# A change to a kernel

A Trainium2 kernel in raw Bass. Each change is traced through the code before it is run; then its result is given, and at the end why.

## The inputs

From the reference program:

~~~python
kernel_name = 'mk_decoder_postln_d1_seqx_r4_f02ba1'
~~~

The reference program's inputs, by name, type and shape:

~~~text
x: float32 [16, 256, 256]
ctx_1024: float32 [16, 256, 256]
itok_BxSx2_0_63: int32 [16, 256, 2]
L0_attn_qkv_weight: float32 [768, 256]
L0_attn_proj_weight: float32 [256, 256]
L0_attn_proj_bias: float32 [256]
L0_xattn_Wq: float32 [256, 256]
L0_xattn_Wk: float32 [256, 256]
L0_xattn_Wv: float32 [256, 256]
L0_xattn_Wo: float32 [256, 256]
L0_xattn_bo: float32 [256]
L0_ffn_U1: float32 [256, 64]
L0_ffn_V1: float32 [64, 1024]
L0_ffn_b1: float32 [1024]
L0_ffn_U2: float32 [1024, 64]
L0_ffn_V2: float32 [64, 256]
L0_ffn_b2: float32 [256]
~~~

## The kernel

This version passes the check below. Parts that the changes do not touch are left out, as marked.

~~~python
from contextlib import ExitStack
import numpy as np
import concourse.bass as bass
from concourse import mybir
F32 = mybir.dt.float32
F32R = mybir.dt.float32r
F16 = mybir.dt.float16
I32 = mybir.dt.int32
U32 = mybir.dt.uint32
ALU = mybir.AluOpType
ACT = mybir.ActivationFunctionType
AX = mybir.AxisListType
P = 128
B, T, C = 16, 256, 256
TT = T // P
CC = C // P
H1, D1 = 32, 8
G1 = P // D1
H2, D2 = 16, 16
PR = 2 * D2
TR = P // 2
SR = PR + D2
NB = 3
HEADS = [8 * c + 2 * e + 4 * s + f for c in range(CC) for e in range(2) for s in range(2) for f in range(2)]
NQ = 8
HC = 4
HP = 32
VW = P + G1
R, F = 64, 1024
FB = 512
NFB = B * T // FB
NF = F // P
SCALE = float(D2) ** -0.5
LN_EPS = 1e-5
DEN_EPS = 1e-15
MAX_UNIT = 256.0
MAX_CLAMP = 1.6e7
MAGIC = 1.5 * 2.0 ** 23
TWO_PI = 2 * np.pi
PI_A = 6.28125
PI_B = float(np.float32(np.float32((TWO_PI - PI_A) * 2 ** 20).round() / 2 ** 20))
PI_C = float(np.float32(TWO_PI - PI_A - PI_B))
HALF_PI = float(np.float32(np.pi / 2))
PI_LOW = 3.1415925
def wait(eng, sem, value):
    if not isinstance(value, int) or value > 0:
        eng.wait_ge(sem, value)
def build(nc, a):
    ctx = ExitStack()
    with ctx:
        def sb(name, shape, dt=F32):
            return ctx.enter_context(nc.sbuf_tensor(name, shape, dt))
        def pb(name, shape, dt=F32):
            return ctx.enter_context(nc.psum_tensor(name, shape, dt))
        def sem(name):
            return ctx.enter_context(nc.semaphore(name))
        def parts(name, shape):
            return sb(name + "_h", shape, F32R), sb(name + "_l", shape, F32R)
# ... lines 59 to 99 left out
        rden1 = sb("rden1", [P, TT, CC, G1])
        lin_tm = sb("lin_tm", [P, TT, C])
        lin_fm = parts("lin_fm", [P, CC, T])
        y1 = sb("y1", [P, TT, C])
# ... lines 104 to 120 left out
        k_blk = [sb(f"k_blk{i}", [P, HC, 2, T], F16) for i in range(NB)]
        v_aug = [sb(f"v_aug{i}", [P, TT, H2, HP]) for i in range(NB)]
        nmax = sb("nmax", [P, TT, 2, NQ])
        nmax_c = sb("nmax_c", [P, TT, 2, NQ])
        shift16 = sb("shift16", [P, TT, P], F16)
        o_tok = sb("o_tok", [P, H2 // HC, T // HP, HP])
        stage_v1 = o_tok[:].rearrange("p q b r -> p (q b r)")
        rden2 = sb("rden2", [P, H2 // HC, T // HP])
        att_fm = parts("att_fm", [P, CC, T])
        att_raw = sb("att_raw", [P, CC, T])
# ... lines 131 to 149 left out
        SC = [pb(f"SC{i}", [P, HC, T]) for i in range(2)]
        FR = [pb(f"FR{i}", [P, 512]) for i in range(2)]
        BK = [pb(f"BK{i}", [P, 512]) for i in range(2)]
# ... lines 153 to 189 left out
        s_pvc_ev, s_pvd_ev = sem("s_pvc_ev"), sem("s_pvd_ev")
        s_att_ev, s_attt_ev, s_wo_ev, s_x2t_ev, s_p_ev = map(
            sem, ("s_att_ev", "s_attt_ev", "s_wo_ev", "s_x2t_ev", "s_p_ev"))
        s_gelu, s_qf_ev, s_y3 = map(sem, ("s_gelu", "s_qf_ev", "s_y3"))
        s_q_part, s_k_part = sem("s_q_part"), sem("s_k_part")
# ... lines 195 to 197 left out
        s_shift_part, s_shift = sem("s_shift_part"), sem("s_shift")
        s_rden2 = sem("s_rden2")
        s_st1, s_mv1, s_ve1 = sem("s_st1"), sem("s_mv1"), sem("s_ve1")
        s_st2, s_mv2, s_ve2 = sem("s_st2"), sem("s_mv2"), sem("s_ve2")
# ... lines 202 to 206 left out
        def wait_apart(eng, sem, value):
            wait(eng, sem, value)
            eng.sem_inc(s_apart, 1)
        N_W_REST = 5
        N_K_DMA, N_Q_DMA = 4, 2
        def on(i):
            return 0 <= i < B
        LAST = B - 1
        S1_GROUPS = (0, 2, 1, 3)
        def flat(ap):
            return ap.rearrange("p a b -> p (a b)")
        stages = (early[:, 12 * T:14 * T], x2b_flat[:, 0:2 * T], early[:, 14 * T:16 * T],
                  flat(x2_fm[:]), x2b_flat[:, 2 * T:4 * T], flat(x2_tm[:]))
        split = [(early[:, (8 + 2 * c) * T:(10 + 2 * c) * T], w_kv1[0][:, c], w_kv1[1][:, c]) for c in range(CC)]
        split += [(st, flat(tiles[0][:]), flat(tiles[1][:]))
                  for st, tiles in zip(stages, (w_q1, w_k2, w_v2, w_p1, w_q2, w_o2))]
        split += [(stage_v1, w_v1[0][:], w_v1[1][:]), (stage_d2, w_d2[0][:], w_d2[1][:])]
        N_STAGED = [16, 16, 16, 16, 16, 16, 16, 16, 32, 32]
        KV1, KV1_C1, Q1, K2, V2, P1, Q2, O2, V1, DD2 = range(10)
        N_DVE_LO = 6
        SA, SB = SC
# ... lines 228 to 231 left out
        def _(sp):
            def load_x_fm(m):
                wait(sp, s_xs, m - 1)
                sp.dma_start(x_fm[:, m % 2], a["x_fm"][m]).then_inc(s_x_fm[m % 2], 16)
            def load_x_tm(m):
                wait(sp, s_proj_ev, m - 1)
                sp.dma_start(x_tm[:, m % 2], a["x_tm"][m]).then_inc(s_x_tm[m % 2], 16)
            def load_c(m):
                wait(sp, s_cs, m - 1)
                sp.dma_start(c_fm[:, m % 2], a["c_fm"][m]).then_inc(s_c_fm[m % 2], 16)
            def place_k(n):
                sp.wait_ge(s_k_rope, n + 1)
                wait(sp, s_s2_mm, NQ * (n - 2))
                for e in range(2):
                    for s in range(2):
                        for f in range(2):
                            src, dst = PR * (e + 2 * s) + D2 * f, TR * s + D2 * f
                            sp.dma_start(
                                k_blk[n % NB][dst:dst + D2].rearrange("p (c e) f t -> p c e f t", e=2)[:, :, e, f],
                                k_rope[src:src + D2]).then_inc(s_k_placed[n % NB][e], 16)
            def place_q(n):
                sp.wait_ge(s_q_rope, n + 1)
                grp = q_grp[n % NB][:].rearrange("p (c e) t -> p e c t", e=2)
                for s in range(2):
                    src, dst = TR * s + PR, TR * s
                    sp.dma_start(grp[dst:dst + PR, 1], grp[src:src + PR, 0]).then_inc(s_q_placed[n % NB], 16)
            def stage_in(k, dst, name):
                sp.dma_start(dst, a[name]).then_inc(s_stage[k], 16)
            for c in range(2):
                sp.dma_start(pos[64 * c:64 * c + 64], a["pos"][c].unsqueeze(0).broadcast_to([4, B, T])
                             ).then_inc(s_pos, 16)
            load_x_fm(0)
# ... lines 264 to 290 left out
            def tables_in(lo, hi, done):
                for i, dst in enumerate((cos_t, sin_t)):
                    sp.dma_start(dst[:, lo:hi], a["rope"][i].rearrange("c h f n -> (c h f) n")[:, lo:hi].unsqueeze(0)
                                 .broadcast_to([8, D2, hi - lo])).then_inc(done, 16)
            def tables_of_pair(k):
                tables_in((2 * k + 2) * T, (2 * k + 4) * T, s_tab_in[k % 2])
            tables_in(0, 2 * T, s_tab_first)
            def keep(q):
                sp.wait_ge(s_x2b, q + 1)
                sp.dma_start(a["x2"][q], x2b[:, q % 2]).then_inc(s_x2_out[q % 2], 16)
            sp.dma_start(b_o2[:], a["b_o2"].unsqueeze(0).broadcast_to([P, C])).then_inc(s_b_o2, 16)
            load_x_fm(2)
            stage_in(O2, split[O2][0], "w_o2")
# ... lines 304 to 315 left out
            place_k(1)
            sp.dma_start(b_ff2[:], a["b_ff2"].unsqueeze(0).broadcast_to([P, C])).then_inc(s_b_ff2, 16)
            tables_of_pair(0)
            load_x_tm(3)
# ... lines 320 to 335 left out
            def fetch(i, h):
                sp.dma_start(x2_blk[:, h], a["x2"][bass.ds(2 * i + h, 1)].rearrange("o p t c -> (o p) t c")
                             ).then_inc(s_x2_in[h], 16)
            def ffn_block(i, more=True):
                for h in range(2):
                    if more:
                        sp.wait_ge(s_y3, 2 * i + h + 3)
                        fetch(i + 1, h)
                for h in range(2):
                    sp.wait_ge(s_y, 4 * i + 2 * h + 2)
                    sp.dma_start(a["out"][bass.ds(2 * i + h, 1)].rearrange("o p t c -> (o p) t c"),
                                 y_out[:, h]).then_inc(s_out[h], 16)
            sp.wait_ge(s_proj_ev, B)
            for h in range(2):
                sp.wait_ge(s_x2_out[h], 16)
                fetch(0, h)
            keep(LAST - 1)
            keep(LAST)
            for h in range(2):
                sp.wait_ge(s_x2_out[h], 16 * (B // 2))
# ... lines 356 to 361 left out
        def _(pool):
            def split_in(m, src, dst, loaded, used, s_hi, s_lo):
                pool.wait_ge(loaded[m % 2], 16 * (m // 2 + 1))
                for done, count in used:
                    wait(pool, done, count)
                hi, lo, x = flat(dst[0][:]), flat(dst[1][:]), flat(src[:, m % 2])
                pool.tensor_scalar(hi, x, 1.0, 0.0, ALU.mult, ALU.add).then_inc(s_hi, 1)
                pool.wait_ge(s_hi, m + 1)
                pool.tensor_tensor(lo, x, hi.bitcast(F32), ALU.subtract).then_inc(s_lo, 1)
            def split_x(m):
                split_in(m, x_fm, xs_fm, s_x_fm, ((s_kv1_mm, 2 * m), (s_q1_mm, m)), s_x_hi, s_xs)
            def split_c(m):
                split_in(m, c_fm, cs_fm, s_c_fm, ((s_v2_mm, m), (s_k2_mm, m)), s_c_hi, s_cs)
            def residual_bias(m):
                pool.wait_ge(s_x_tm[m % 2], 16 * (m // 2 + 1))
                if m == 0:
                    pool.wait_ge(s_b_p1, 16)
                pool.tensor_tensor(x_tm[:, m % 2], x_tm[:, m % 2], b_p1[:].unsqueeze(1).broadcast_to([P, TT, C]),
                                   ALU.add).then_inc(s_xb, 1)
            def rope_k(n):
                cos, sin = (t[:, n * T:(n + 1) * T].unsqueeze(1).broadcast_to([P, CC, T]) for t in (cos_t, sin_t))
                if n == 1:
                    pool.wait_ge(s_tab_first, 32)
                if n >= 2 and n % 2 == 0:
                    pool.wait_ge(s_tab_in[(n // 2 - 1) % 2], 32 * ((n // 2 - 1) // 2 + 1))
                pool.wait_ge(s_k2_ev, n + 1)
                pool.tensor_tensor(k_cos[:], k16[:], cos, ALU.mult).then_inc(s_k_part, 1)
                pool.wait_ge(s_k_rot, n + 1)
                pool.tensor_tensor(k_sin[:], k_rot[:], sin, ALU.mult).then_inc(s_k_part, 1)
                if n >= 1:
                    for e in range(2):
                        pool.wait_ge(s_k_placed[(n - 1) % NB][e], 16 * N_K_DMA * ((n - 1) // NB + 1))
                pool.wait_ge(s_k_part, 2 * n + 2)
                pool.tensor_tensor(k_rope[:], k_cos[:], k_sin[:], ALU.add).then_inc(s_k_rope, 1)
            def rope_q(n):
                cos, sin = (t[:, n * T:(n + 1) * T].unsqueeze(1).broadcast_to([P, CC, T]) for t in (cos_t, sin_t))
                pool.wait_ge(s_q2_ev, n + 1)
                pool.tensor_tensor(q_cos[:], q16[:], cos, ALU.mult).then_inc(s_q_part, 1)
                pool.wait_ge(s_q_rot, n + 1)
                pool.tensor_tensor(q_sin[:], rot[:], sin, ALU.mult).then_inc(s_q_part, 1)
                wait(pool, s_s2_mm, NQ * (n - 2))
                pool.wait_ge(s_q_part, 2 * n + 2)
                pool.tensor_tensor(q_grp[n % NB][:].rearrange("p (c e) t -> p e c t", e=2)[:, 0], q_cos[:], q_sin[:],
                                   ALU.add).then_inc(s_q_rope, 1)
            def att_lo(p):
                pool.wait_ge(s_att_hi, p + 1)
                pool.wait_ge(s_att_raw, p + 1)
                pool.tensor_tensor(flat(att_fm[1][:]), flat(att_raw[:]), flat(att_fm[0][:]).bitcast(F32), ALU.subtract
                                   ).then_inc(s_attt_ev, 1)
            def rstd1(n):
                if n == 0:
                    pool.wait_ge(s_half, 1)
                pool.wait_ge(s_ve1, 2 * n + 2)
                pool.tensor_tensor(rs1[:], ve1[:], minus_half[:], ALU.pow).then_inc(s_rs1, 1)
                pool.wait_ge(s_rs1, n + 1)
                pool.tensor_tensor(mr1[:], nm1[:], rs1[:], ALU.mult).then_inc(s_mr1, 1)
            def residual2(n):
                pool.wait_ge(s_x1, 2 * n + 2)
                if n == 0:
                    pool.wait_ge(s_b_o2, 16)
                wait(pool, s_wo_ev, n - 2)
                pool.tensor_tensor(x1b[:, n % NB], x1_tm[:], b_o2[:].unsqueeze(1).broadcast_to([P, TT, C]),
                                   ALU.add).then_inc(s_x1b, 1)
            def norm2(q):
                pool.wait_ge(s_ve2, 2 * q + 2)
                pool.tensor_tensor(rs2[:], ve2[:], minus_half[:], ALU.pow).then_inc(s_rs2, 1)
                pool.wait_ge(s_rs2, q + 1)
                wait(pool, s_x2t_mm, q)
                for t in range(TT):
                    pool.tensor_scalar(x2_tm[:, t], y2[:, t], nm2[:, t:t + 1], rs2[:, t:t + 1],
                                       ALU.add, ALU.mult).then_inc(s_x2, 1)
            def keep_x2(q):
                pool.wait_ge(s_x2, 2 * q + 2)
                if q == 0:
                    pool.wait_ge(s_b_ff2, 16)
                wait(pool, s_x2_out[q % 2], 16 * (q // 2))
                pool.tensor_tensor(x2b[:, q % 2], x2_tm[:],
                                   b_ff2[:].unsqueeze(1).broadcast_to([P, TT, C]), ALU.add).then_inc(s_x2b, 1)
            def step(b):
                n, m, p, q = b + 2, b + 3, b - 1, b - 2
                if on(q):
                    norm2(q)
                if on(n):
                    rstd1(n)
                if on(m + 1):
                    split_x(m + 1)
                if on(n):
                    rope_k(n)
                if on(p):
                    att_lo(p)
                if on(m):
                    residual_bias(m)
                if on(q):
                    keep_x2(q)
                if on(n):
                    rope_q(n)
                if on(n):
                    residual2(n)
                if on(m):
                    split_c(m)
            pool.memset(minus_half[:], -0.5).then_inc(s_half, 1)
            pool.memset(kv1_tm[:], 1.0).then_inc(s_ones, 1)
            for i in range(NB):
                pool.memset(k_blk[i][:].bitcast(F32), 0.0).then_inc(s_k_zeros, 1)
            for i in range(NB):
                pool.memset(v_aug[i][:], 1.0).then_inc(s_v_ones, 1)
            split_x(0)
            pool.wait_ge(s_w_lo, KV1_C1 + 1)
            split_c(0)
            def weights_lo(k, done):
                pool.wait_ge(s_w_hi, k + 1)
                src, hi, lo = split[k]
                pool.tensor_tensor(lo, src, hi.bitcast(F32), ALU.subtract).then_inc(done, 1)
            split_x(1)
            residual_bias(0)
            split_c(1)
            weights_lo(Q2, s_qo_lo)
            rstd1(0)
            split_x(2)
            residual2(0)
            residual_bias(1)
            pool.wait_ge(s_q_rope, 1)
            rope_k(1)
            split_c(2)
            rstd1(1)
            weights_lo(O2, s_qo_lo)
            split_x(3)
            residual2(1)
            weights_lo(V1, s_ff_lo)
            weights_lo(DD2, s_ff_lo)
            residual_bias(2)
            for b in range(B):
                step(b)
            norm2(LAST - 1)
            keep_x2(LAST - 1)
            att_lo(LAST)
            norm2(LAST)
            keep_x2(LAST)
            def norm3(i):
                for h in range(2):
                    pool.wait_ge(s_ve3, 4 * i + 2 * h + 2)
                    pool.tensor_tensor(rs3[:, h], ve3[:, h], minus_half[:], ALU.pow).then_inc(s_rs3, 1)
                    wait_apart(pool, s_rs3, 2 * i + h + 1)
                    if not isinstance(i, int) or i > 0:
                        wait_apart(pool, s_out[h], 16 * i)
                    for t in range(TT):
                        pool.tensor_scalar(y_out[:, h, t], y3[:, h, t], nm3[:, h, t:t + 1], rs3[:, h, t:t + 1],
                                           ALU.add, ALU.mult).then_inc(s_y, 1)
            norm3(0)
            with pool.Fori(1, NFB) as i:
                norm3(i)
        @block.scalar
        def _(act):
            act.dma_start(freq[:], a["freq"]).then_inc(s_pos, 16)
            act.dma_start(c_fm[:, 0], a["c_fm"][0]).then_inc(s_c_fm[0], 16)
            for k, name in ((K2, "w_k2"), (V2, "w_v2")):
                act.dma_start(split[k][0], a[name]).then_inc(s_stage[k], 16)
            act.dma_start(ident16[:], a["ident16"]).then_inc(s_w_rest, 16)
            act.dma_start(b_p1[:], a["b_p1"].unsqueeze(0).broadcast_to([P, C])).then_inc(s_b_p1, 16)
            def weights_hi(k):
                act.wait_ge(s_stage[k], N_STAGED[k])
                src, hi, _ = split[k]
                act.activation(hi, src, ACT.Copy).then_inc(s_w_hi, 1)
            for k in (KV1, KV1_C1, Q1, K2, V2):
                weights_hi(k)
            act.wait_ge(s_ang, 8)
            act.activation(tab[:, 0], red[:, 1], ACT.Sin).then_inc(s_tab, 1)
            act.activation(tab[:, 1], red[:, 0], ACT.Sin).then_inc(s_tab, 1)
            act.activation(tab[:, 2], red[:, 0], ACT.Sin, scale=-1.0).then_inc(s_tab, 1)
            act.wait_ge(s_ones, 1)
            def ev_q1(m):
                act.wait_ge(s_q1_mm, m + 1)
                act.activation(q1_fm[:].rearrange("p c t -> p (c t)"), BK[0][:], ACT.Relu).then_inc(s_q1_ev, 1)
            def ev_kv1(m, t, src):
                act.wait_ge(s_kv1_mm, 2 * m + t + 1)
                act.activation(kv1_tm[:, t, :, 0:P], src[:].rearrange("p (c e) -> p c e", e=P),
                               ACT.Relu).then_inc(s_kv1_ev, 1)
            def ev_v2(n, src=BK[0]):
                if n == 0:
                    act.wait_ge(s_v_ones, NB)
                act.wait_ge(s_v2_mm, n + 1)
                act.activation(v_aug[n % NB][:, :, :, 0:D2],
                               src[:].rearrange("p (t h d) -> p t h d", t=TT, h=H2),
                               ACT.Copy).then_inc(s_v2_ev, 1)
            def ev_k2(n, src=FR[0]):
                act.wait_ge(s_k2_mm, n + 1)
                wait(act, s_k_rope, n)
                act.activation(flat(k16[:]), src[:], ACT.Copy).then_inc(s_k2_ev, 1)
            def ev_q2(n, src=FR[0]):
                act.wait_ge(s_q2_mm, n + 1)
                wait(act, s_q_rope, n)
                act.activation(flat(q16[:]), src[:], ACT.Copy).then_inc(s_q2_ev, 1)
            def ev_shift(b):
                act.wait_ge(s_shift_mm, b + 1)
                act.activation(q_grp[b % NB][TR + PR:P], shift_t16[TR + PR:P].unsqueeze(1).broadcast_to([PR, HC, T]),
                               ACT.Copy).then_inc(s_shift_ev, 1)
            def ev_lint(m, src=FR[0]):
                act.wait_ge(s_lint_mm, m + 1)
                act.activation(flat(lin_fm[0][:]), src[:], ACT.Copy).then_inc(s_lin_hi, 1)
            def norm1(n):
                act.wait_ge(s_mr1, n + 1)
                wait(act, s_x1b, n)
                for t in range(TT):
                    act.activation(x1_tm[:, t], y1[:, t], ACT.Identity, bias=mr1[:, t:t + 1],
                                   scale=rs1[:, t:t + 1]).then_inc(s_x1, 1)
            def ev_att(p):
                act.wait_ge(s_att_raw, p + 1)
                wait(act, s_wo_mm, p)
                act.activation(flat(att_fm[0][:]), flat(att_raw[:]), ACT.Copy).then_inc(s_att_hi, 1)
            def ev_x1(n, src=FR[0]):
                act.wait_ge(s_x1t_mm, n + 1)
                act.activation(flat(x1_fm[0][:]), src[:], ACT.Copy).then_inc(s_x1_hi, 1)
            def ev_x2t(q):
                act.wait_ge(s_x2t_mm, q + 1)
                act.activation(x2_fm[:].rearrange("p c t -> p (c t)"), FR[1][:], ACT.Copy).then_inc(s_x2t_ev, 1)
            def ev_p(q):
                act.wait_ge(s_p_mm, q + 1)
                wait(act, s_p_ev, q)
                act.activation(p_hi[R:P], FR[1][R:P, 0:T], ACT.Copy).then_inc(s_p_hi, 1)
                act.activation(p_fm[0:R, q * T:(q + 1) * T], FR[1][0:R, 0:T], ACT.Copy).then_inc(s_p_hi, 1)
            def exp_chunk(b, j):
                if b == 0 and j == 0:
                    act.wait_ge(s_tab_out, 16 * 8)
                    act.wait_ge(s_w_lo, N_DVE_LO)
                    act.wait_ge(s_qo_lo, 2)
                    act.wait_ge(s_ff_lo, 2)
                act.wait_ge(s_s2_mm, NQ * b + j + 1)
                wait(act, s_pv_mm, NQ * b + j - 3)
                act.activation(probs[:, j % 4], SB[:], ACT.Exp, scale=SCALE).then_inc(s_exp, 1)
            def step(b):
                n, m, p, q = b + 2, b + 3, b - 1, b - 2
                if on(p):
                    exp_chunk(p, 7)
                if on(b):
                    ev_shift(b)
                if on(m):
                    ev_kv1(m, 0, FR[1])
                    ev_q1(m)
                if on(b):
                    exp_chunk(b, 0)
                if on(m):
                    ev_kv1(m, 1, FR[0])
                if on(b):
                    exp_chunk(b, 1)
                if on(n):
                    norm1(n)
                if on(n):
                    ev_k2(n)
                if on(b):
                    exp_chunk(b, 2)
                if on(n):
                    ev_x1(n)
                if on(p):
                    ev_att(p)
                if on(b):
                    exp_chunk(b, 3)
                if on(q):
                    ev_x2t(q)
                if on(n):
                    ev_q2(n)
                if on(q):
                    ev_p(q)
                if on(b):
                    exp_chunk(b, 4)
                if on(b):
                    exp_chunk(b, 5)
                if on(n):
                    ev_v2(n)
                if on(m):
                    ev_lint(m)
                if on(b):
                    exp_chunk(b, 6)
            ev_kv1(0, 0, FR[1])
            ev_kv1(0, 1, FR[0])
            ev_q1(0)
            weights_hi(P1)
            ev_k2(0, SA0)
            ev_v2(0, SA1)
            weights_hi(Q2)
            ev_kv1(1, 0, SB0)
            ev_lint(0, SA0)
            ev_kv1(1, 1, SB1)
            ev_q1(1)
            norm1(0)
            ev_k2(1, SA0)
            ev_x1(0, SB0)
            ev_v2(1)
            ev_q2(0, SB1)
# ... lines 650 to 661 left out
            for b in range(B):
                step(b)
            exp_chunk(LAST, 7)
            act.sem_inc(s_gelu, 4)
            def gelu(i, f):
                wait(act, s_u2_mm, NF * i + f + 1)
                act.wait_ge(s_h_mm, NF * i + f + 1)
                act.activation(gel[:, f % 4], SC[f % 4 // 2][:].rearrange("p h t -> p (h t)")[
                    :, FB * (f % 2):FB * (f % 2) + FB], ACT.Gelu_apprx_tanh,
                    bias=b_ff1[:, f:f + 1]).then_inc(s_gelu, 1)
            def ev_qf(i):
                act.wait_ge(s_u2_mm, NF * i + NF + 4)
                act.activation(qf_fm[0][:], FR[0][:], ACT.Copy).then_inc(s_qf_hi, 1)
            act.wait_ge(s_pv_mm, NQ * B)
            gelu(0, 0)
            gelu(0, 1)
            ev_att(LAST)
            for f in range(2, 6):
                gelu(0, f)
            ev_x2t(LAST - 1)
            gelu(0, 6)
            ev_p(LAST - 1)
            gelu(0, 7)
            ev_x2t(LAST)
            ev_p(LAST)
            with act.Fori(1, NFB) as i:
                ev_qf(i - 1)
# ... lines 689 to 692 left out
        def _(dve):
# ... lines 694 to 698 left out
            dve.wait_ge(s_ang, 1)
            dve.tensor_scalar(ang[:], ang[:], freq[:, 0:1], None, ALU.mult).then_inc(s_ang, 1)
            dve.wait_ge(s_ang, 2)
            for k, quarter in enumerate((0.0, 0.25)):
                ins = dve.tensor_scalar(turns[:, k], ang[:], 1.0 / TWO_PI, quarter, ALU.mult, ALU.add)
            ins.then_inc(s_ang, 1)
            dve.wait_ge(s_ang, 3)
            dve.tensor_scalar(turns[:], turns[:], MAGIC, -MAGIC, ALU.add, ALU.add).then_inc(s_ang, 1)
            dve.wait_ge(s_ang, 4)
            dve.scalar_tensor_tensor(red[:], turns[:], -PI_A, ang[:].unsqueeze(1).broadcast_to([P, 2, T]),
                                     ALU.mult, ALU.add).then_inc(s_ang, 1)
            dve.wait_ge(s_ang, 5)
            dve.scalar_tensor_tensor(red[:], turns[:], -PI_B, red[:], ALU.mult, ALU.add).then_inc(s_ang, 1)
            def weights_lo(k):
                dve.wait_ge(s_w_hi, k + 1)
                src, hi, lo = split[k]
                dve.tensor_tensor(lo, src, hi.bitcast(F32), ALU.subtract).then_inc(s_w_lo, 1)
            weights_lo(KV1)
            dve.wait_ge(s_ang, 6)
            dve.scalar_tensor_tensor(red[:], turns[:], -PI_C, red[:], ALU.mult, ALU.add).then_inc(s_ang, 1)
            weights_lo(KV1_C1)
            dve.wait_ge(s_ang, 7)
# ... lines 721 to 728 left out
            def vk(n, src=FR[1]):
                dve.wait_ge(s_vk_mm, n + 1)
                dve.tensor_tensor(vk_sb[:], src[:, 0:CC * VW].rearrange("p (c e) -> p c e", c=CC),
                                  vk_mask[:].unsqueeze(1).broadcast_to([P, CC, VW]), ALU.mult).then_inc(s_vk_ev, 1)
            def lin(n, src=FR):
                den = [src[t][:, 0:CC * VW].rearrange("p (c e) -> p c e", c=CC) for t in range(TT)]
# ... lines 735 to 740 left out
                for t in range(TT):
                    for c in range(CC):
                        ins = dve.tensor_tensor(
                            lin_tm[:, t, c * P:(c + 1) * P].rearrange("p (h e) -> p h e", h=G1),
                            den[t][:, c, 0:P].rearrange("p (h e) -> p h e", h=G1),
                            rden1[:, t, c].unsqueeze(2).broadcast_to([P, G1, D1]), ALU.mult)
                    ins.then_inc(s_lin_ev, 1)
            def turn_halves(dst, src, s_rot):
                dve.stream_shuffle(dst[:].bitcast(U32), src[:].bitcast(U32), [i ^ (D2 // 4) for i in range(32)]
                                   ).then_inc(s_rot, 1)
            def k_halves(n):
                dve.wait_ge(s_k2_ev, n + 1)
                turn_halves(k_rot, k16, s_k_rot)
            def rope_k_first():
                cos, sin = (t[:, 0:T].unsqueeze(1).broadcast_to([P, CC, T]) for t in (cos_t, sin_t))
                dve.wait_ge(s_tab_first, 32)
                dve.tensor_tensor(k_cos[:], k16[:], cos, ALU.mult).then_inc(s_k_part, 1)
                dve.wait_ge(s_k_rot, 1)
                dve.tensor_tensor(k_sin[:], k_rot[:], sin, ALU.mult).then_inc(s_k_part, 1)
                dve.wait_ge(s_k_part, 2)
                dve.tensor_tensor(k_rope[:], k_cos[:], k_sin[:], ALU.add).then_inc(s_k_rope, 1)
            def q_halves(n):
                dve.wait_ge(s_q2_ev, n + 1)
                turn_halves(rot, q16, s_q_rot)
            def rope_q(n):
                q_halves(n)
                if n == 0:
                    dve.wait_ge(s_q_zeros, NB)
                cos, sin = (t[:, n * T:(n + 1) * T].unsqueeze(1).broadcast_to([P, CC, T]) for t in (cos_t, sin_t))
                dve.tensor_tensor(q_cos[:], q16[:], cos, ALU.mult).then_inc(s_q_part, 1)
                dve.wait_ge(s_q_rot, n + 1)
                dve.tensor_tensor(q_sin[:], rot[:], sin, ALU.mult).then_inc(s_q_part, 1)
            def rope_q_sum(n):
                wait(dve, s_s2_mm, NQ * (n - 2))
                dve.wait_ge(s_q_part, 2 * n + 2)
                dve.tensor_tensor(q_grp[n % NB][:].rearrange("p (c e) t -> p e c t", e=2)[:, 0], q_cos[:], q_sin[:],
                                  ALU.add).then_inc(s_q_rope, 1)
            def lint(n, src=FR[0]):
                dve.wait_ge(s_lin_hi, n + 1)
                dve.tensor_tensor(flat(lin_fm[1][:]), src[:], flat(lin_fm[0][:]).bitcast(F32), ALU.subtract
                                  ).then_inc(s_lint_ev, 1)
            def add1(n, src=FR[1]):
                dve.wait_ge(s_proj_mm, n + 1)
                dve.wait_ge(s_xb, n + 1)
                wait(dve, s_x1, 2 * n)
                dve.tensor_tensor(y1[:], src[:].rearrange("p (t c) -> p t c", t=TT), x_tm[:, n % 2], ALU.add
                                  ).then_inc(s_proj_ev, 1)
            def stats(y, ready, st, s_st, mv, s_mv, base):
                dve.wait_ge(*ready)
                for t in range(TT):
                    dve.bn_stats(st[:, t], y[:, t]).then_inc(s_st, 1)
                for t in range(TT):
                    wait_apart(dve, s_st, base + t + 1)
                    dve.bn_aggr(mv[:, t], st[:, t]).then_inc(s_mv, 1)
                dve.wait_ge(s_mv, base + TT)
            def stats1(n):
                stats(y1, (s_proj_ev, n + 1), st1, s_st1, mv1, s_mv1, 2 * n)
                dve.tensor_scalar(ve1[:], mv1[:, :, 1], LN_EPS, None, ALU.add).then_inc(s_ve1, 1)
                dve.tensor_scalar(nm1[:], mv1[:, :, 0], -1.0, None, ALU.mult).then_inc(s_ve1, 1)
            def ev_x1(n, src=FR[0]):
                dve.wait_ge(s_x1_hi, n + 1)
                dve.tensor_tensor(flat(x1_fm[1][:]), src[:], flat(x1_fm[0][:]).bitcast(F32), ALU.subtract
                                  ).then_inc(s_x1t_ev, 1)
            def ev_p(p):
                dve.wait_ge(s_p_hi, 2 * p + 2)
                dve.tensor_tensor(p_fm[R:P, p * T:(p + 1) * T], FR[1][R:P, 0:T], p_hi[R:P].bitcast(F32),
                                  ALU.subtract).then_inc(s_p_ev, 1)
            def row_max(b, c, src=SA):
                t, q = c % TT, S1_GROUPS[c // TT]
                dve.wait_ge(s_s1_mm, NQ * b + c + 1)
                dve.tensor_reduce(nmax[:, t, :, 2 * q:2 * q + 2], src[:].rearrange("p (s f) t -> p s f t", s=2),
                                  AX.X, ALU.max, negate=True).then_inc(s_max, 1)
            def shift(b):
                dve.wait_ge(s_max, NQ * b + NQ)
                dve.tensor_scalar(nmax_c[:], nmax[:], MAX_CLAMP, -MAX_CLAMP, ALU.min, ALU.max).then_inc(s_shift_part, 1)
                dve.wait_ge(s_shift_part, 2 * b + 1)
                src = nmax_c[:].rearrange("p t u h -> p (t u) h")
                out = shift16[:].rearrange("p t (u z h) -> p (t u) z h", u=2, z=NQ)
                dve.tensor_scalar(out[:, :, 6], src, 1.0 / MAX_UNIT, None, ALU.mult).then_inc(s_shift_part, 1)
                dve.wait_ge(s_shift_part, 2 * b + 2)
                dve.scalar_tensor_tensor(out[:, :, 7], out[:, :, 6], -MAX_UNIT, src,
                                         ALU.mult, ALU.add).then_inc(s_shift, 1)
            def ev_shift(b):
                dve.wait_ge(s_shift_mm, b + 1)
                dve.tensor_copy(q_grp[b % NB][PR:2 * PR], shift_t16[PR:2 * PR].unsqueeze(1).broadcast_to([PR, HC, T])
                                ).then_inc(s_shift_ev, 1)
            def turn_pv(b, half):
                dve.wait_ge(s_pv_mm, NQ * b + NQ // 2 * (half + 1))
                dve.transpose(o_tok[:, 2 * half:2 * half + 2].rearrange("p q b r -> p (q b r)"), BK[half][:]
                              ).then_inc((s_pvc_ev, s_pvd_ev)[half], 1)
            def att_norm(p):
                dve.wait_ge(s_pvc_ev, p + 1)
                dve.wait_ge(s_pvd_ev, p + 1)
                dve.reciprocal(rden2[:], o_tok[:, :, :, D2]).then_inc(s_rden2, 1)
                dve.wait_ge(s_rden2, p + 1)
                out = flat(lin_tm[:]).rearrange("p (q b u d) -> p q b u d", q=2, b=T // HP, u=2)
                for half in range(2):
                    part = slice(2 * half, 2 * half + 2)
                    dve.tensor_tensor(out[:, :, :, half], o_tok[:, part, :, 0:D2],
                                      rden2[:, part].unsqueeze(3).broadcast_to([P, 2, T // HP, D2]), ALU.mult
                                      ).then_inc(s_att_ev, 1)
                dve.wait_ge(s_att_ev, 2 * p + 2)
                wait(dve, s_attt_ev, p)
                dve.transpose(flat(att_raw[:]), flat(lin_tm[:])).then_inc(s_att_raw, 1)
            def add2(p):
                dve.wait_ge(s_wo_mm, p + 1)
                dve.wait_ge(s_x1b, p + 1)
                wait(dve, s_x2, 2 * p)
                dve.tensor_tensor(y2[:], BK[1][:].rearrange("p (t c) -> p t c", t=TT), x1b[:, p % NB], ALU.add
                                  ).then_inc(s_wo_ev, 1)
            def stats2(p):
                stats(y2, (s_wo_ev, p + 1), st2, s_st2, mv2, s_mv2, 2 * p)
                dve.tensor_scalar(ve2[:], mv2[:, :, 1], LN_EPS, None, ALU.add).then_inc(s_ve2, 1)
                dve.tensor_scalar(nm2[:], mv2[:, :, 0], -1.0, None, ALU.mult).then_inc(s_ve2, 1)
            def step(b):
                n1, n, m, p, q = b + 1, b + 2, b + 3, b - 1, b - 2
                if on(n):
                    add1(n)
                if on(b):
                    ev_shift(b)
                if on(n1):
                    row_max(n1, 0)
                if on(q):
                    stats2(q)
                if on(n1):
                    row_max(n1, 1)
                if on(n):
                    stats1(n)
                if on(p):
                    turn_pv(p, 1)
                if on(n1):
                    row_max(n1, 2)
                if on(p):
                    att_norm(p)
                if on(n1):
                    row_max(n1, 3)
                if on(n):
                    k_halves(n)
                if on(n):
                    ev_x1(n)
                if on(m):
                    vk(m)
                if on(n1):
                    row_max(n1, 4)
                if on(n):
                    q_halves(n)
                if on(q):
                    ev_p(q)
                if on(p):
                    add2(p)
                if on(n1):
                    row_max(n1, 5)
                if on(b):
                    turn_pv(b, 0)
                if on(m):
                    lin(m)
                if on(n1):
                    row_max(n1, 6)
                if on(m):
                    lint(m)
                if on(n1):
                    row_max(n1, 7)
                    shift(n1)
            vk(0, BK[1])
            weights_lo(P1)
            lin(0)
            k_halves(0)
            lint(0, SA0)
            add1(0, SA1)
            stats1(0)
            rope_k_first()
            vk(1, BK[1])
            k_halves(1)
            ev_x1(0, SB0)
            lin(1)
            rope_q(0)
            rope_q_sum(0)
            lint(1)
            row_max(0, 0)
            add1(1, FR[0])
            row_max(0, 1, SB)
            stats1(1)
            row_max(0, 2)
            vk(2, BK[1])
            row_max(0, 3, SB)
            lin(2, (BK[1], BK[0]))
            ev_x1(1, FR[1])
            row_max(0, 4)
            rope_q(1)
            rope_q_sum(1)
            row_max(0, 5, SB)
            lint(2, FR[1])
            row_max(0, 6)
            row_max(0, 7, SB)
            shift(0)
            for b in range(B):
                step(b)
            dve.sem_inc(s_qf_ev, 1)
            dve.sem_inc(s_y3, 2)
            turn_pv(LAST, 1)
            att_norm(LAST)
            stats2(LAST - 1)
            add2(LAST)
            ev_p(LAST - 1)
            stats2(LAST)
            ev_p(LAST)
            def ffn_block(i):
                dve.wait_ge(s_qf_hi, i + 1)
                dve.tensor_tensor(qf_fm[1][:], FR[0][:], qf_fm[0][:].bitcast(F32), ALU.subtract
                                  ).then_inc(s_qf_ev, 1)
                for h in range(2):
                    dve.wait_ge(s_ff_mm, 2 * i + h + 1)
                    dve.wait_ge(s_x2_in[h], 16 * (i + 1))
                    if not isinstance(i, int) or i > 0:
                        dve.wait_ge(s_y, 4 * i - 2 + 2 * h)
                    dve.tensor_tensor(y3[:, h], BK[h][:].rearrange("p (t c) -> p t c", t=TT), x2_blk[:, h], ALU.add
                                      ).then_inc(s_y3, 1)
                for h in range(2):
                    stats(y3[:, h], (s_y3, 2 * i + h + 3), st3[:, h], s_st3, mv3[:, h], s_mv3, 4 * i + 2 * h)
                    dve.tensor_scalar(ve3[:, h], mv3[:, h, :, 1], LN_EPS, None, ALU.add).then_inc(s_ve3, 1)
                    dve.tensor_scalar(nm3[:, h], mv3[:, h, :, 0], -1.0, None, ALU.mult).then_inc(s_ve3, 1)
            ffn_block(0)
            with dve.Fori(1, NFB) as i:
                ffn_block(i)
        @block.tensor
        def _(pe):
            def product(out, lhs, rhs, chunks=range(CC)):
                for c in chunks:
                    for k, (i, j) in enumerate(((0, 0), (0, 1), (1, 0))):
                        mm = pe.matmul(out, lhs(i, c), rhs(j, c), start=(c + k == 0), stop=(c + k == CC + 1))
                return mm
            def feature_major(out, w, col, x):
                for o in range(CC):
                    mm = product(out[:, o * T:(o + 1) * T],
                                 lambda i, c: w[i][:, c, col + o * P:col + (o + 1) * P], lambda i, c: x[i][:, c])
                return mm
            def q1(m):
                if m >= 3:
                    pe.wait_ge(s_v2_ev, m - 1)
                feature_major(BK[0], w_q1, 0, xs_fm).then_inc(s_q1_mm, 1)
            def kv1(m, t, out):
                if t == 0:
                    pe.wait_ge(s_xs, m + 1)
                    if m >= 3:
                        pe.wait_ge(s_proj_ev, m)
                product(out[:], lambda i, c: xs_fm[i][:, c, t * P:(t + 1) * P],
                        lambda i, c: w_kv1[i][:, c]).then_inc(s_kv1_mm, 1)
            def kv1_first():
                pe.wait_ge(s_xs, 1)
                for c in range(CC):
                    pe.wait_ge(s_w_lo, KV1 + c + 1)
                    for t in range(TT):
                        mm = product((FR[1], FR[0])[t][:], lambda i, c: xs_fm[i][:, c, t * P:(t + 1) * P],
                                     lambda i, c: w_kv1[i][:, c], chunks=(c,))
                        if c == CC - 1:
                            mm.then_inc(s_kv1_mm, 1)
            def project(dst, src, w, t):
                return product(dst[:, t * C:(t + 1) * C], lambda i, c: src[i][:, c, t * P:(t + 1) * P],
                               lambda i, c: w[i][:, c])
            def k2(n, out=FR[0]):
                pe.wait_ge(s_cs, n + 1)
                if on(n + 1) and n >= 2:
                    pe.wait_ge(s_kv1_ev, 2 * (n + 1) + 2)
                feature_major(out, w_k2, 0, cs_fm).then_inc(s_k2_mm, 1)
            def v2(n, out=BK[0]):
                if n >= 2:
                    pe.wait_ge(s_pvc_ev, n - 1)
                for t in range(TT):
                    mm = project(out, cs_fm, w_v2, t)
                mm.then_inc(s_v2_mm, 1)
            def vk(m, out=FR[1]):
                pe.wait_ge(s_kv1_ev, 2 * m + 2)
                for c in range(CC):
                    for t in range(TT):
                        mm = pe.matmul(out[:, c * VW:(c + 1) * VW], kv1_tm[:, t, c, 0:P], kv1_tm[:, t, CC + c],
                                       start=(t == 0), stop=(t == TT - 1))
                mm.then_inc(s_vk_mm, 1)
# ... lines 1018 to 1029 left out
            def turn(dst, src, done):
                for c in range(CC):
                    for t in range(TT):
                        mm = pe.transpose(dst[:, c * T + t * P:c * T + (t + 1) * P], src[:, t, c * P:(c + 1) * P],
                                          ident[:])
                mm.then_inc(done, 1)
            def lin_t(m, out=FR[0]):
                pe.wait_ge(s_lin_ev, 2 * m + 2)
                turn(out, lin_tm, s_lint_mm)
            def proj1(m, out=FR[1]):
                pe.wait_ge(s_lint_ev, m + 1)
                for t in range(TT):
                    mm = project(out, lin_fm, w_p1, t)
                mm.then_inc(s_proj_mm, 1)
            def x1_t(n, out=FR[0]):
                pe.wait_ge(s_x1, 2 * n + 2)
                if n >= 2:
                    pe.wait_ge(s_k2_ev, n + 1)
                turn(out, x1_tm, s_x1t_mm)
            def q2(n, out=FR[0]):
                pe.wait_ge(s_x1t_ev, n + 1)
                feature_major(out, w_q2, 0, x1_fm).then_inc(s_q2_mm, 1)
            def scores1(n, c):
                t, q = c % TT, S1_GROUPS[c // TT]
                out = SC[c % 2] if n == 0 else SA
                if n == 0 and c == 0:
                    pe.wait_ge(s_k_const, 16 * 2 * NB)
                if c == 0:
                    pe.wait_ge(s_k_placed[n % NB][0], 16 * N_K_DMA * (n // NB + 1))
                    pe.wait_ge(s_q_rope, n + 1)
                if c == HC:
                    pe.wait_ge(s_k_placed[n % NB][1], 16 * N_K_DMA * (n // NB + 1))
                    pe.wait_ge(s_q_placed[n % NB], 16 * N_Q_DMA * (n // NB + 1))
                wait(pe, s_max, NQ * n + c if n > 0 else c - 1)
                for s in range(2):
                    rows = slice(TR * s, TR * s + SR)
                    mm = pe.matmul(out[:, 2 * s:2 * s + 2].rearrange("p h t -> p (h t)"),
                                   q_grp[n % NB][rows, q, t * P:(t + 1) * P],
                                   k_blk[n % NB][rows, q].rearrange("p f t -> p (f t)"), start=True, stop=True)
                mm.then_inc(s_s1_mm, 1)
# ... lines 1070 to 1081 left out
            def scores2(b, j):
                q, t = j // 2, j % 2
                if j == 0:
                    pe.wait_ge(s_shift_ev, 2 * b + 2)
                wait(pe, s_exp, NQ * b + j)
                for f in range(2):
                    for s in range(2):
                        rows = slice(TR * s, TR * (s + 1))
                        mm = pe.matmul(SB[:, 2 * s + f], k_blk[b % NB][rows, q, f, t * P:(t + 1) * P],
                                       q_grp[b % NB][rows, q], start=True, stop=True)
                mm.then_inc(s_s2_mm, 1)
            def pv(b, j):
# ... lines 1094 to 1101 left out
                for k in range(HC):
                    mm = pe.matmul(BK[q // 2][HP * k:HP * (k + 1), (q % 2) * T:(q % 2 + 1) * T],
                                   v_aug[b % NB][:, t, HC * q + k], probs[:, j % 4, k],
                                   start=(t == 0), stop=(t == TT - 1))
                mm.then_inc(s_pv_mm, 1)
            def wo(p):
                if p == 0:
                    pe.wait_ge(s_qo_lo, 2)
                pe.wait_ge(s_attt_ev, p + 1)
                for t in range(TT):
                    mm = project(BK[1], att_fm, w_o2, t)
                mm.then_inc(s_wo_mm, 1)
            def x2_t(q):
                pe.wait_ge(s_x2, 2 * q + 2)
                if on(q + 5):
                    pe.wait_ge(s_vk_ev, q + 6)
                elif q + 5 == B:
                    pe.wait_ge(s_proj_ev, B)
                else:
                    pe.wait_ge(s_p_ev, q)
                turn(FR[1], x2_tm, s_x2t_mm)
            def p_ff(q):
                pe.wait_ge(s_x2t_ev, q + 1)
                for c in range(CC):
                    mm = pe.matmul(FR[1][:, 0:T], w_u1[:, c], x2_fm[:, c], start=(c == 0), stop=(c == CC - 1))
                mm.then_inc(s_p_mm, 1)
            def step(b):
# ... lines 1129 to 1139 left out
                    scores1(n1, 1)
                if on(b):
                    scores2(b, 0)
                if on(p):
                    pv(p, 6)
                    pv(p, 7)
                if on(m):
                    kv1(m, 1, FR[0])
                if on(n1):
                    scores1(n1, 2)
                if on(b):
                    scores2(b, 1)
                if on(n):
                    k2(n)
                if on(n1):
                    scores1(n1, 3)
                if on(b):
                    scores2(b, 2)
                    pv(b, 0)
                    pv(b, 1)
                if on(n):
                    x1_t(n)
                if on(m):
                    vk(m)
                if on(n1):
                    scores1(n1, 4)
                if on(b):
                    scores2(b, 3)
                if on(q):
                    x2_t(q)
                if on(n):
                    q2(n)
                if on(p):
                    wo(p)
                if on(q):
                    p_ff(q)
                if on(n1):
                    scores1(n1, 5)
                if on(b):
                    scores2(b, 4)
                    pv(b, 2)
                    pv(b, 3)
                if on(m):
                    lin(m, 0, FR[0])
                    lin(m, 1, FR[1])
                if on(n1):
                    scores1(n1, 6)
                if on(b):
                    scores2(b, 5)
                if on(n):
                    v2(n)
                if on(m):
                    lin_t(m)
                if on(n1):
                    scores1(n1, 7)
                if on(b):
                    scores2(b, 6)
                    pv(b, 4)
                    pv(b, 5)
                if on(m):
                    proj1(m)
            pe.wait_ge(s_ones, 1)
            for _ in range(6):
                pe.matmul(BK[1][:], kv1_tm[:, 0, 0, 0:P], kv1_tm[:].rearrange("p t c e -> p (t c e)")[:, 0:512],
                          start=True, stop=True)
            kv1_first()
            pe.wait_ge(s_w_lo, Q1 + 1)
            q1(0)
# ... lines 1208 to 1255 left out
            for b in range(B):
                step(b)
            scores2(LAST, 7)
            pv(LAST, 6)
            pv(LAST, 7)
            pe.sem_inc(s_u2_mm, 4)
            pe.wait_ge(s_ff_lo, 2)
            def h_ff(i, f):
                wait_apart(pe, s_gelu, NF * i + f + 1)
                out = SC[f % 4 // 2][:].rearrange("p h t -> p (h t)")[:, FB * (f % 2):FB * (f % 2) + FB]
                for k in range(2):
                    mm = pe.matmul(out, w_v1[k][:, f * P:(f + 1) * P], p_fm[:, bass.ds(i * FB, FB)],
                                   start=(k == 0), stop=(k == 1))
                mm.then_inc(s_h_mm, 1)
            def u2_ff(i, f):
                for k in range(2):
                    pe.wait_ge(s_gelu, NF * i + f + k + 5)
                    if f + k == 0:
                        pe.wait_ge(s_qf_ev, i + 1)
                    pe.matmul(FR[0][R * k:R * k + R, :], w_u2[:, f + k], gel[:, (f + k) % 4],
                              start=(f == 0), stop=(f == NF - 2)).then_inc(s_u2_mm, 1)
            def v2_ff(i):
                pe.wait_ge(s_qf_ev, i + 2)
                for h in range(2):
                    pe.wait_ge(s_y3, 2 * i + h + 1)
                    for t in range(TT):
                        tok = slice((2 * h + t) * P, (2 * h + t + 1) * P)
                        for k, (a_, b_) in enumerate(((0, 0), (0, 1), (1, 0))):
                            mm = pe.matmul(BK[h][:, t * C:(t + 1) * C], qf_fm[a_][:, tok], w_d2[b_][:],
                                           start=(k == 0), stop=(k == 2))
                    mm.then_inc(s_ff_mm, 1)
            def ffn_block(i):
                pe.wait_ge(s_p_ev, 2 * i + 2)
                for f in range(0, NF, 2):
                    h_ff(i, f)
                    h_ff(i, f + 1)
                    if f == 4:
                        v2_ff(i - 1)
                    if f >= 2:
                        u2_ff(i, f - 2)
                u2_ff(i, NF - 2)
# ... lines 1297 to 1303 left out
            h_ff(0, 5)
            wo(LAST)
            u2_ff(0, 2)
            x2_t(LAST - 1)
            p_ff(LAST - 1)
            h_ff(0, 6)
            h_ff(0, 7)
            u2_ff(0, 4)
            u2_ff(0, 6)
            x2_t(LAST)
            p_ff(LAST)
            with pe.Fori(1, NFB) as i:
                ffn_block(i)
            v2_ff(NFB - 1)
def kernel(**inputs):
    import concourse.bacc as bacc
    from concourse.bass_utils import run_bass_kernel_spmd
    def chunks(w):
        return np.ascontiguousarray(w.reshape(-1, P, w.shape[1]).transpose(1, 0, 2))
# ... lines 1323 to 1327 left out
    for i in range(NQ):
        shift_rows[D2 + i, i] = MAX_UNIT
        shift_rows[D2 + NQ + i, i] = 1.0
    by_group = [D2 * h + d for h in HEADS for d in range(D2)]
    by_turned = [D2 * HEADS[HC * (2 * half + q) + k] + d
                 for q in range(2) for k in range(HC) for half in range(2) for d in range(D2)]
    inv_freq = np.float32(1.0) / np.float32(100.0) ** (np.arange(0, 8, 2, dtype=np.float32) / np.float32(8))
    arrays = {
# ... lines 1336 to 1358 left out
        "freq": np.tile(np.repeat(inv_freq, B), 2).reshape(P, 1).astype(np.float32),
# ... lines 1360 to 1362 left out
    aps = {k: nc.dram_tensor(f"in_{k}", v.shape, mybir.dt.from_np(v.dtype), kind="ExternalInput").ap()
           for k, v in arrays.items()}
    aps["rope"] = nc.dram_tensor("rope_tables", (2, 2, 2, 4, B * T), F16, kind="Internal").ap()
    aps["x2"] = nc.dram_tensor("x2_kept", (B, P, TT, C), F32, kind="Internal").ap()
    aps["out"] = nc.dram_tensor("out_0", (B, P, TT, C), F32, kind="ExternalOutput").ap()
# ... lines 1368 to 1372 left out
~~~

## The check

Each version is built for the chip and then run in the instruction-level simulator with its race detector on. The run must end, and the outputs must be finite and agree with the reference within bounds. A version can fail by a data race, a semaphore race, a deadlock, NaN or inf, wrong values, a read of memory that it has not written, or a refusal by the build. The simulator fills memory that was never written with NaN and refuses most reads of bytes that still belong to an earlier tile. The race detector takes semaphore waits and drains, with what follows from them, as order. Queue order serves between TensorE's matmuls and transposes, except in the row-tile case below; on another engine it does not order a compute instruction's write after an earlier compute instruction's read, whatever the distance. It also counts as data races, when nothing orders them, two engines on one PSUM bank and 32-partition quadrant, reads included; two matmuls from different row tiles of one tiling mode into one bank and quadrant; and two Pool instructions in which different Q7 cores both read or both write the same 16 partitions, the cores being counted from each operand's start partition. A wait on an engine's compute instruction covers its earlier compute instructions. Most reads of SBUF or PSUM bytes last written under another tensor's name are refused, padding included.

## Change 1, to the kernel above

~~~diff
--- before.py
+++ after.py
@@ -403,6 +403,14 @@
                 pool.wait_ge(s_q_part, 2 * n + 2)
                 pool.tensor_tensor(q_grp[n % NB][:].rearrange("p (c e) t -> p e c t", e=2)[:, 0], q_cos[:], q_sin[:],
                                    ALU.add).then_inc(s_q_rope, 1)
+            def att_scale(p):
+                pool.wait_ge(s_rden2, p + 1)
+                out = flat(lin_tm[:]).rearrange("p (q b u d) -> p q b u d", q=2, b=T // HP, u=2)
+                for half in range(2):
+                    part = slice(2 * half, 2 * half + 2)
+                    pool.tensor_tensor(out[:, :, :, half], o_tok[:, part, :, 0:D2],
+                                       rden2[:, part].unsqueeze(3).broadcast_to([P, 2, T // HP, D2]), ALU.mult
+                                       ).then_inc(s_att_ev, 1)
             def att_lo(p):
                 pool.wait_ge(s_att_hi, p + 1)
                 pool.wait_ge(s_att_raw, p + 1)
@@ -445,6 +453,8 @@
                     rstd1(n)
                 if on(m + 1):
                     split_x(m + 1)
+                if on(p):
+                    att_scale(p)
                 if on(n):
                     rope_k(n)
                 if on(p):
@@ -494,6 +504,7 @@
                 step(b)
             norm2(LAST - 1)
             keep_x2(LAST - 1)
+            att_scale(LAST)
             att_lo(LAST)
             norm2(LAST)
             keep_x2(LAST)
@@ -611,10 +622,10 @@
                     exp_chunk(b, 2)
                 if on(n):
                     ev_x1(n)
+                if on(b):
+                    exp_chunk(b, 3)
                 if on(p):
                     ev_att(p)
-                if on(b):
-                    exp_chunk(b, 3)
                 if on(q):
                     ev_x2t(q)
                 if on(n):
@@ -832,13 +843,7 @@
                 dve.wait_ge(s_pvc_ev, p + 1)
                 dve.wait_ge(s_pvd_ev, p + 1)
                 dve.reciprocal(rden2[:], o_tok[:, :, :, D2]).then_inc(s_rden2, 1)
-                dve.wait_ge(s_rden2, p + 1)
-                out = flat(lin_tm[:]).rearrange("p (q b u d) -> p q b u d", q=2, b=T // HP, u=2)
-                for half in range(2):
-                    part = slice(2 * half, 2 * half + 2)
-                    dve.tensor_tensor(out[:, :, :, half], o_tok[:, part, :, 0:D2],
-                                      rden2[:, part].unsqueeze(3).broadcast_to([P, 2, T // HP, D2]), ALU.mult
-                                      ).then_inc(s_att_ev, 1)
+            def att_turn(p):
                 dve.wait_ge(s_att_ev, 2 * p + 2)
                 wait(dve, s_attt_ev, p)
                 dve.transpose(flat(att_raw[:]), flat(lin_tm[:])).then_inc(s_att_raw, 1)
@@ -876,6 +881,8 @@
                     row_max(n1, 3)
                 if on(n):
                     k_halves(n)
+                if on(p):
+                    att_turn(p)
                 if on(n):
                     ev_x1(n)
                 if on(m):
@@ -939,6 +946,7 @@
             dve.sem_inc(s_y3, 2)
             turn_pv(LAST, 1)
             att_norm(LAST)
+            att_turn(LAST)
             stats2(LAST - 1)
             add2(LAST)
             ev_p(LAST - 1)
@@ -1169,10 +1177,10 @@
                     x2_t(q)
                 if on(n):
                     q2(n)
+                if on(q):
+                    p_ff(q)
                 if on(p):
                     wo(p)
-                if on(q):
-                    p_ff(q)
                 if on(n1):
                     scores1(n1, 5)
                 if on(b):
~~~

### Trace

1. The hunks in order.
- Pool, new `att_scale(p)`: waits `s_rden2 >= p+1`, reads `o_tok` and `rden2`, writes `lin_tm`, increments `s_att_ev` twice.
- Pool `step`: `att_scale(p)` between `split_x(m+1)` and `rope_k(n)`. The tail adds `att_scale(LAST)` before `att_lo(LAST)`.
- ACT `step`: `exp_chunk(b, 3)` now precedes `ev_att(p)`.
- DVE: `att_norm` loses the `s_rden2` wait and both multiplies. A new `att_turn` keeps the `s_att_ev` and `s_attt_ev` waits and the transpose `lin_tm` to `att_raw`.
- DVE `step`: `att_turn(p)` after `k_halves(n)`. The tail adds `att_turn(LAST)`.
- PE `step`: `p_ff(q)` (FR[1]) now precedes `wo(p)` (BK[1]).

2. Legality. `o_tok`, `rden2` and `lin_tm` are fp32 SBUF tensors, each spanning partitions 0 to 127, so every Q7 core keeps its own 16 partitions. `out[:, :, :, half]` is [128, 2, 8, 16], `o_tok[:, part, :, 0:16]` is [128, 2, 8, 16], and the broadcast matches. The two halves write disjoint columns. No PSUM operand appears and no memory is added.

3. Reads in `att_scale(p)`. The reciprocal follows `s_pvc_ev >= p+1` and `s_pvd_ev >= p+1`, so `s_rden2 >= p+1` covers both transposes into `o_tok` and the write of `rden2`. `s_att_ev` reaches 2 at p=0, 16 at p=7 and 32 at p=15, matching `2 * p + 2`. Pool is now its only incrementer.

4. Is the Pool write of `lin_tm` ordered after earlier readers? With b = p+1, the last readers are PE `lin_t(b+2)` and the DVE transpose of p-1, both in step b-1. DVE `lint(b+2)` waits `s_lin_hi`, which follows `s_lint_mm`, and it precedes reciprocal(p) on DVE; the Pool wait on that reciprocal carries the order. The transpose of p-1 is an earlier DVE instruction and is covered by the same wait.

5. Are later DVE writes ordered after the Pool accesses? `turn_pv(b, 0)`, `lin(m)`, `turn_pv(b, 1)` of step b+1 and reciprocal(p+1) all follow `att_turn(p)` on DVE, whose `dve.wait_ge(s_att_ev, 2 * p + 2)` covers both Pool instructions. `lin(m)` against the DVE transpose reading `lin_tm`: `ev_p(q)` waits `s_p_hi`, and ACT `ev_p(q)` follows `ev_att(p)`, which waits `s_att_raw`. `add2(p)` also waits `s_wo_mm >= p+1`, behind `s_attt_ev`, behind `att_lo`'s `s_att_raw >= p+1`; this closes it for every p.

6. Deadlock, middle trip b=5 (p=4, n=7, q=3, m=8). The new delay is that Pool `rope_k(7)` comes after reciprocal(4).
- Reciprocal(4) follows `row_max(6, 2)` and `turn_pv(4, 1)`, needing PE `scores1(6, 2)` and `pv(4, 7)`. Pool items before `att_scale` need `stats2(3)` and `stats1(7)`, both earlier on DVE.
- `att_scale(4)` waits only on `s_rden2`, so `att_turn(4)` needs nothing from `rope_k(7)`.
- `k_halves(7)` needs ACT `ev_k2(7)`, which waits `s_k_rope >= 7` from the previous step.
- `att_turn(4)` waits `s_attt_ev >= 4` from `att_lo(3)` of step 4.
- ACT `exp_chunk(5, 3)` needs PE `scores2(5, 3)`, after `x1_t(7)`, `vk(8)` and `scores1(6, 4)`. The last waits `s_max >= 52`, which is `row_max(6, 3)`, before `att_turn`. None needs `ev_att(4)`.
- `p_ff(3)` needs `ev_x2t(3)`, after `ev_att(4)`, after `att_turn(4)`. `wo(4)` needs `att_lo(4)`, after `rope_k(7)`, which needs `k_halves(7)`.
No cycle forms. Trips b=0 and b=1 run subsets of this chain.

7. PE swap, FR[1]. `p_ff(q)` waits `s_x2t_ev >= q+1` for the ACT read of FR[1]; `x2_t(q)` before it waits for the DVE read in `vk(m)`. Losing the `s_attt_ev` wait of `wo` removes nothing that `p_ff` uses. Readers `ev_p` wait `s_p_mm` and `s_p_hi` as before.

8. PE swap, BK[1]. `wo(p)` writes it after DVE `turn_pv(p, 1)` reads it; the chain `s_attt_ev`, `s_att_raw`, `att_turn` covers that read. `add2(p)` waits `s_wo_mm`. `ev_att(p)` waits `s_wo_mm >= p` before rewriting `att_fm[0]`, and `att_lo` inherits that through `s_att_hi`.

9. Orders that the old positions supplied by transitivity. ACT formerly passed `s_att_raw` before `exp_chunk(b, 3)`, and PE `scores2(b, 4)` waits on that exp. PE still passes `s_attt_ev` in `wo(p)` before `scores2(b, 4)`, so that knowledge is kept. `exp_chunk(b, 3)` writes `probs[:, 3]` under `s_pv_mm >= 8b`, which is `pv(b-1, 7)`, and reads SB under `s_s2_mm`. Formerly `s_wo_mm` preceded `s_p_mm`, so ACT `ev_p` implied `wo(p)`; `ev_q2`, `ev_p`, `ev_v2` and `ev_lint` touch neither BK[1] nor `att_fm`. DVE `ev_p` is followed by the explicit `s_wo_mm` wait of `add2`.

10. Pool neighbours. `split_x` before and `rope_k` after share no tensor with `att_scale`. `att_lo(p)` reads `att_raw` under `s_att_raw >= p+1`; the next transpose into it waits `s_attt_ev >= p+1`.

11. `stage_v1` aliases `o_tok`. Pool `weights_lo(V1)` reads it in the prologue; the first `turn_pv(0, 0)` follows `pv(0, ·)`, behind `exp_chunk(0, 0)` and its `s_ff_lo >= 2`. It is the same tensor name.

12. Tail. Pool runs `norm2(14)`, which waits `s_ve2 >= 30`, then `keep_x2(14)`, then `att_scale(15)`. DVE runs `turn_pv(15, 1)`, `att_norm(15)`, `att_turn(15)`, then `stats2(LAST - 1)`. Is `s_ve2 = 30` reachable before `att_turn(15)`? In the loop q = b-2 ends at 13 for b=15, so `s_ve2` reaches 28. The increments to 29 and 30 come only from `stats2(14)`, which is queued behind `att_turn(15)`. That waits `s_att_ev >= 32`; the loop's `att_scale` ends at p=14, giving 30. Values 31 and 32 come only from Pool `att_scale(15)`, queued behind `norm2(14)`. DVE waits on Pool and Pool waits on DVE.

13. Could the omitted lines add increments? The Pool block is printed whole, and the DVE tail is printed whole; its `sem_inc` calls touch neither `s_ve2` nor `s_att_ev`. Parts of `lin`, `shift_t` and the PE `step` are left out, and the cycle does not pass through them.

14. Weighing. The loop trips show no unordered access and no cycle. The tail holds a two-engine cycle between `dve.wait_ge(s_att_ev, 32)` and `pool.wait_ge(s_ve2, 30)` that is certain on every schedule. The forecast is a deadlock after the last loop trip.

Verdict before the run: it deadlocks (chance of passing: 2 in 100).

### Result

The version deadlocked.

~~~text
DeadlockException: Deadlock detected!
simulate(): machine quiescent with 38 timeline(s) still parked — deadlock:
  core 0 I-1288: parked on SemWait { wait: SyncWait { sync_type: semaphore, id: 223, ant_name: Some("s_ve2"), wait_mode: sem_ge_imm, wait_value: Some(30), wait_reg: None }, receive_overhead_ns: 35 }
  core 0 I-2296: parked on SemWait { wait: SyncWait { sync_type: semaphore, id: 158, ant_name: Some("s_att_raw"), wait_mode: sem_ge_imm, wait_value: Some(16), wait_reg: None }, receive_overhead_ns: 4 }
  core 0 I-3833: parked on SemWait { wait: SyncWait { sync_type: semaphore, id: 200, ant_name: Some("s_att_ev"), wait_mode: sem_ge_imm, wait_value: Some(32), wait_reg: None }, receive_overhead_ns: 11 }
  core 0 I-434: parked on SemWait { wait: SyncWait { sync_type: semaphore, id: 235, ant_name: Some("s_x2b"), wait_mode: sem_ge_imm, wait_value: Some(15), wait_reg: None }, receive_overhead_ns: 0 }
  core 0 I-7839: parked on SemWait { wait: SyncWait { sync_type: semaphore, id: 201, ant_name: Some("s_attt_ev"), wait_mode: sem_ge_imm, wait_value: Some(16), wait_reg: None }, receive_overhead_ns: 29 }
[cut]
~~~

## Trying a fix

Step 12 found it: Pool's `s_ve2` wait for 30 and DVE's `s_att_ev` wait for 32 block each other; the `s_att_raw`, `s_attt_ev` and `s_x2b` waits follow. The message is cut. `att_scale(LAST)` must precede `norm2(LAST - 1)`, matching DVE's tail order.

~~~diff
--- before.py
+++ after.py
@@ -503,7 +503,7 @@
             for b in range(B):
                 step(b)
+            att_scale(LAST)
             norm2(LAST - 1)
             keep_x2(LAST - 1)
-            att_scale(LAST)
             att_lo(LAST)
             norm2(LAST)
~~~

`att_scale(LAST)` needs only the reciprocal, which DVE issues before `att_turn(LAST)`. Its two increments bring `s_att_ev` to 32; DVE then reaches `stats2(LAST - 1)` and raises `s_ve2` to 30 for `norm2(LAST - 1)`. The moved call shares no tensor with the two calls it passes, and no count changes. The remaining risk is a race hidden by the deadlock, for instance in left-out waits around FR[1] or BK[1] after the PE swap. Chance of passing: 88 in 100.

The patched version passed the check.

The pass confirms that with `att_scale(LAST)` first in Pool's tail the run ends, and that no race lay hidden behind the deadlock in the simulator, the PE swap included. It settles nothing about the chip. The patch cures the fault: it adds no wait, changes no count and keeps the multiplies on Pool and both reorderings. The doubt about left-out waits around FR[1] and BK[1] did not come true.

## Why change 1 failed

The rule is that no wait in a tail may stand, on its own queue, before the work that its supplier waits for. Before the change DVE incremented `s_att_ev` itself inside `att_norm`, so that wait did not depend on Pool's tail. A chip would hang too (not run): the Trainium skill's page "Debugging Trainium Hangs" names an unsatisfiable set of semaphore waits as a cause of hangs.

The trace in hindsight. Step 12 decided it: its values 30 for `s_ve2` and 32 for `s_att_ev` are those of I-1288 and I-3833. Step 5 holds: `add2(p)` stands between the transpose and `lin(m)` for p = 0 to 11, the only values of p after which a `lin(m)` follows; `lin(3)` in step 0 has no earlier transpose to wait for. Step 13's "DVE tail is printed whole" holds. Step 6's need of reciprocal(4) for PE `scores1(6, 2)` passes the left-out head of the PE `step`; the run reaching the tail settles that the loop holds no cycle. Step 6 is incomplete where it lists what the Pool items before `att_scale(4)` need: `split_x(9)` also waits `s_kv1_mm >= 18` and `s_q1_mm >= 9`, which PE supplies with `kv1(8, 1)` and `q1(8)`. `kv1(8, 1)` stands before `scores1(6, 2)`, which reciprocal(4) needs anyway; the place of `q1(8)` is not printed, and for it only the run answers. The patched version keeps the loop unchanged and passes, so the race detector found no race in what steps 4 to 11 cover, in the simulator only.

To carry over. When work that increments a semaphore moves to another engine, check the epilogue as well as the loop: for each tail wait, find the instruction that supplies the last increments and confirm that it is not queued behind a wait for work that stands after that tail wait on the waiting engine.
